# A change to a kernel

A Trainium2 kernel in raw Bass. Each change is traced through the code before it is run; then its result is given, and at the end why.

## The inputs

From the reference program:

~~~python
kernel_name = 'mk_seq_preln_d1_jaxref_r8_34f60e'
_drawn_inputs = setup_inputs
def setup_inputs(seed: int=0):
    np.random.seed(seed)
    _w = jnp.asarray
    def _L0_attn_setup():
        import jax, jax.numpy as jnp
        import numpy as np
        EPS = 1e-05
        NUM_HEADS = 16
        FEATURE_DIM = 16
        CHUNK = 64
        def _phi(x):
            f = x.shape[-1]
            return (x[..., :, None] * x[..., None, :]).reshape(*x.shape[:-1], f * f)
        key = jax.random.key(seed)
        ks = jax.random.split(key, 5)
        b, l, d = (4, 256, 128)
        h, f = (NUM_HEADS, FEATURE_DIM)
        hd = d // h
        scale = 0.02
        return {'hidden_states': jax.random.normal(ks[0], (b, l, d), jnp.float32), 'Wq': jax.random.normal(ks[1], (d, h * f), jnp.float32) * scale, 'Wk': jax.random.normal(ks[2], (d, h * f), jnp.float32) * scale, 'Wv': jax.random.normal(ks[3], (d, h * hd), jnp.float32) * scale, 'Wo': jax.random.normal(ks[4], (h * hd, d), jnp.float32) * scale}
    _L0_attn_in = _L0_attn_setup()
    def _L0_ffn_setup():
        import jax, jax.numpy as jnp
        import numpy as np
        B, S, D, E, K = (4, 256, 128, 8, 2)
        H = 4 * D
        key = jax.random.key(seed)
        ks = jax.random.split(key, 4)
        sc = lambda n: 1.0 / np.sqrt(n)
        return {'x': jax.random.normal(ks[0], (B, S, D), jnp.float32), 'gate_w': jax.random.normal(ks[1], (D, E), jnp.float32) * sc(D), 'gate_b': jnp.zeros((E,), jnp.float32), 'w1': jax.random.normal(ks[2], (E, D, H), jnp.float32) * sc(D), 'b1': jnp.zeros((E, H), jnp.float32), 'w2': jax.random.normal(ks[3], (E, H, D), jnp.float32) * sc(H), 'b2': jnp.zeros((E, D), jnp.float32)}
    _L0_ffn_in = _L0_ffn_setup()
    _d = {'L0_attn_hidden_states': _L0_attn_in['hidden_states'], 'L0_attn_Wq': _L0_attn_in['Wq'], 'L0_attn_Wk': _L0_attn_in['Wk'], 'L0_attn_Wv': _L0_attn_in['Wv'], 'L0_attn_Wo': _L0_attn_in['Wo'], 'L0_ffn_gate_w': _L0_ffn_in['gate_w'], 'L0_ffn_gate_b': _L0_ffn_in['gate_b'], 'L0_ffn_w1': _L0_ffn_in['w1'], 'L0_ffn_b1': _L0_ffn_in['b1'], 'L0_ffn_w2': _L0_ffn_in['w2'], 'L0_ffn_b2': _L0_ffn_in['b2']}
    _x0 = _d['L0_attn_hidden_states']
    _d['L0_attn_hidden_states'] = jax.random.normal(jax.random.fold_in(jax.random.key(seed), 1), (16, 256, 128), dtype=_x0.dtype)
    del _x0
    return _d
def setup_inputs(seed=0):
    import zlib
    import numpy as np
    out = dict(_drawn_inputs(seed))
    spreads = {'L0_ffn_gate_b': (0.0, 0.1), 'L0_ffn_b1': (0.0, 0.1), 'L0_ffn_b2': (0.0, 0.1)}
    factors = {}
    for name, (base, spread) in spreads.items():
        noise = np.random.default_rng([zlib.crc32(name.encode()), seed]).standard_normal(out[name].shape)
        drawn = base * np.exp(spread * noise) if base else spread * noise
        out[name] = jnp.asarray(drawn.astype(out[name].dtype))
    for name, factor in factors.items():
        out[name] = (out[name] * factor).astype(out[name].dtype)
    return out
~~~

## The kernel

This version passes the check below. Parts that the changes do not touch are left out, as marked.

~~~python
import numpy as np
import concourse.bass as bass
from concourse import mybir
from contextlib import ExitStack
class Turn:
    def __init__(self, n, lap, slot):
        self.n, self.lap, self.slot = n, lap, slot
def turn(offset, ring, total, lap=None):
    if lap is None:
        return Turn(offset, offset // ring, offset % ring) if 0 <= offset < total else None
    return Turn(lap * ring + offset, lap + offset // ring, offset % ring)
def after(engine, semaphore, count):
    if not (isinstance(count, int) and count <= 0):
        engine.wait_ge(semaphore, count)
def wait_apart(engine, semaphore, count, met):
    if not isinstance(count, int):
        count = engine.to_reg(count)
    engine.wait_ge(*met)
    engine.wait_ge(semaphore, count)
def attention_moe_kernel(nc, x, Wq, Wk, Wv, Wo, gate_w, gate_b, w1, b1, w2, b2, out):
    fp32 = mybir.dt.float32
    bf16 = mybir.dt.bfloat16
    i32 = mybir.dt.int32
    ALU = mybir.AluOpType
    ACT = mybir.ActivationFunctionType
    AX = mybir.AxisListType
    NB, L, D = x.shape
    P = 128
    NTK = L // P
    H, F, HD = 16, 16, 8
    E, _, FF = w1.shape
    FC = FF // P
    TOK = NB * L
    LN_EPS = 1e-5
    ATT_EPS = 1e-5
    TINY = 1e-30
    Q_SCALE = float(F) ** -0.5
    HG = P // F
    NG = H // HG
    PARTS = 3
    K_SLOTS = (0, 0, 0, 1, 1, 2)
    Q_SLOTS = (0, 1, 2, 0, 1, 0)
    SLOTS = len(K_SLOTS)
    KS = SLOTS * F
    GROUPS = 4
    GH = H // GROUPS
    STRIP = 32
    SUB = 16
    REGION = TOK + P
    ROWW = 2 * D + 4
    IDCOL = 2 * D
    NOWHERE = TOK
    TILES = TOK // P + E - 1
    RING = 4
    region = nc.dram_tensor("expert_rows", (E * REGION + P, ROWW), fp32, kind="Internal").ap()
    scratch = nc.dram_tensor("qk_parts", (2, 2, PARTS, H, F, L), bf16, kind="Internal").ap()
    ctx = ExitStack()
    with ctx:
        def sb(name, shape, dt=fp32):
            return ctx.enter_context(nc.sbuf_tensor(name, shape, dt))
        def sem(name):
            return ctx.enter_context(nc.semaphore(name))
# ... lines 63 to 73 left out
        before = sb("before", [P, P], bf16)
        ones = sb("ones", [P, P], bf16)
# ... lines 76 to 80 left out
        token = sb("token", [P, NTK])
        base = sb("base", [P, E])
# ... lines 83 to 103 left out
        row = [sb(f"row{i}", [P, NTK, ROWW]) for i in range(2)]
# ... lines 105 to 110 left out
        logit = sb("logit", [P, NTK, E])
        top = sb("top", [P, NTK])
        shifted = sb("shifted", [P, NTK, E])
        expo = sb("expo", [P, NTK, E])
        esum = sb("esum", [P, NTK])
        rsum = sb("rsum", [P, NTK])
        score = sb("score", [P, NTK, E])
        gap = sb("gap", [P, NTK, E, E])
        ahead = sb("ahead", [P, NTK, E, E])
        rank = sb("rank", [P, NTK, E])
        key0 = sb("key0", [P, NTK, E])
        key = sb("key", [P, NTK, E])
        chosen = sb("chosen", [P, NTK])
        onehot = sb("onehot", [P, NTK, E], bf16)
        picked = sb("picked", [P, NTK, E])
        weight = sb("weight", [P, NTK])
        place = sb("place", [P, NTK, E])
        placed = sb("placed", [P, NTK, E])
        nth = sb("nth", [P, NTK])
        slot_i = [sb(f"slot_i{i}", [P, NTK], i32) for i in range(2)]
        count = sb("count", [1, E])
        count_i = sb("count_i", [1, E], i32)
        ntile_f = sb("ntile_f", [1, E])
        ntile_i = sb("ntile_i", [1, E], i32)
        cum = [sb(f"cum{i}", [1, E]) for i in range(4)]
        passed = sb("passed", [1, TILES, E])
# ... lines 137 to 141 left out
        t_row = sb("t_row", [1, TILES])
        row_i = sb("row_i", [1, TILES], i32)
        expert_i = sb("expert_i", [1, TILES], i32)
        xr = [sb(f"xr{i}", [P, ROWW]) for i in range(RING)]
        xwT = [sb(f"xwT{i}", [P, P]) for i in range(2)]
        hb = [sb(f"hb{i}", [P, FF]) for i in range(2)]
        hT = [sb(f"hT{i}", [P, FF]) for i in range(2)]
        x2b = [sb(f"x2b{i}", [P, D]) for i in range(2)]
        token_of = [sb(f"token_of{i}", [P, 1], i32) for i in range(RING)]
        y_sb = [sb(f"y_sb{i}", [P, D]) for i in range(RING)]
        bank = [ctx.enter_context(nc.psum_tensor(f"bank{i}", [P, 512], fp32)) for i in range(8)]
        score_bank = bank[0:3]
        av_bank = bank[3:5]
        p5, p6, p7 = bank[5], bank[6], bank[7]
        up_bank = bank[0:2]
        xw_bank = bank[2]
        hT_bank = bank[3:5]
        down_bank = bank[5:7]
        attn_w = sem("attn_w")
        moe_w = sem("moe_w")
        pads_in = sem("pads_in")
        pool_const = sem("pool_const")
        pool_step = sem("pool_step")
        dve_const = sem("dve_const")
        x_ln_in = [sem(f"x_ln_in{i}") for i in range(2)]
        x_res_in = [sem(f"x_res_in{i}") for i in range(2)]
# ... lines 168 to 186 left out
        av_done = sem("av_done")
        u_ready = sem("u_ready")
        tu_done = sem("tu_done")
        den_step = sem("den_step")
# ... lines 191 to 193 left out
        wo_done = sem("wo_done")
        x2_ready = sem("x2_ready")
        ln2_step = sem("ln2_step")
        ln2_stats = sem("ln2_stats")
        ln2_var = sem("ln2_var")
        ln2_rstd = sem("ln2_rstd")
        x2n_ready = sem("x2n_ready")
        tx_done = sem("tx_done")
        x2nT_ready = sem("x2nT_ready")
        gate_done = sem("gate_done")
        logit_ready = sem("logit_ready")
        gap_ready = sem("gap_ready")
        shifted_ready = sem("shifted_ready")
        expo_ready = sem("expo_ready")
        route_step = sem("route_step")
        onehot_ready = sem("onehot_ready")
        prefix_done = sem("prefix_done")
        prefix_read = sem("prefix_read")
        row_ready = sem("row_ready")
        rows_out = [sem(f"rows_out{i}") for i in range(2)]
        table_step = sem("table_step")
        counts_ready = sem("counts_ready")
        table_ready = sem("table_ready")
        xr_in = [sem(f"xr_in{i}") for i in range(RING)]
        xwt_done = sem("xwt_done")
        xwT_ready = sem("xwT_ready")
        up_done = sem("up_done")
        hb_ready = sem("hb_ready")
        ht_done = sem("ht_done")
        hT_ready = sem("hT_ready")
        down_done = sem("down_done")
        x2b_ready = sem("x2b_ready")
        y_ready = sem("y_ready")
        y_out = [sem(f"y_out{i}") for i in range(RING)]
        ROUTE_STEPS = 15
        consts = (pool_const, 2)
        ATTN_WEIGHTS = 6 * 16
        MOE_WEIGHTS = 4 * 16
        PERIODS = NB + 5
        LOOP_FROM, LOOP_LAPS = 5, (NB - 7) // 2
        def periods(engine, period):
            def item_at(p, lap=None):
                return lambda lag, total=NB: turn(p - lag, 2, total, lap)
            for p in range(-1, LOOP_FROM):
                period(item_at(p))
            with engine.Fori(0, LOOP_LAPS) as lap:
                for p in range(LOOP_FROM, LOOP_FROM + 2):
                    period(item_at(p, lap))
            for p in range(LOOP_FROM + 2 * LOOP_LAPS, PERIODS):
                period(item_at(p))
        def upto(count):
            return min(count, NB) if isinstance(count, int) else count
        def steps(engine, step):
            def item_at(s, lap=None):
                return lambda lag: turn(s - lag, RING, TILES, lap)
# ... lines 249 to 258 left out
        def _(sp):
# ... lines 260 to 267 left out
            def load_x(b):
                after(sp, xn_ready, b.n - 1)
                sp.dma_start(x_ln[b.slot][:, :, :], x_tiles(b)).then_inc(x_ln_in[b.slot], 16)
            def load_residual(b):
                after(sp, x2_ready, b.n - 1)
                sp.dma_start(x_res[b.slot][:, :, :], x_tiles(b)).then_inc(x_res_in[b.slot], 16)
            def x_tiles(b):
                return x[bass.ds(b.n, 1)].rearrange("a (j p) d -> p (a j) d", p=P)
            def store_parts(b, o):
                wait_apart(sp, low_ready[o], b.n + 1, consts)
                if o == 0:
                    after(sp, stack_in[b.slot], 16 * 2 * SLOTS * b.lap)
                sp.dma_start(scratch[b.slot, o].rearrange("a (g h) f t -> (h f) a g t", g=NG),
                             parts[o][b.slot][:, :, :].rearrange("p a (g t) -> p a g t", g=NG)
                             ).then_inc(parts_out[b.slot], 16)
# ... lines 283 to 287 left out
            def period(at):
                if (b := at(1)):
                    load_stacks(b)
                if (b := at(-2)):
                    load_x(b)
                if (b := at(3)):
                    load_residual(b)
                if (b := at(0)):
                    store_parts(b, 0)
                    store_parts(b, 1)
# ... lines 298 to 300 left out
            for e in range(E):
                n = sp.value_load(count_i[0:1, e:e + 1], min_val=0, max_val=TOK)
                sp.dma_start(region[bass.ds(n + e * REGION, P), :], pad_rows[:, :]).then_inc(pads_in, 16)
            for i in range(2):
                sp.wait_ge(rows_out[i], 16 * NTK * (NB // 2))
            sp.wait_ge(pads_in, 16 * (E + 1))
            sp.wait_ge(table_ready, 1)
            def load_tile(t):
                after(sp, xwt_done, t.n - RING + 1)
                after(sp, x2b_ready, t.n - RING + 1)
                at_row = sp.value_load(row_i[0:1, bass.ds(t.n, 1)], min_val=0, max_val=E * REGION)
                sp.dma_start(xr[t.slot][:, :], region[bass.ds(at_row, P), :]).then_inc(xr_in[t.slot], 16)
# ... lines 313 to 322 left out
        def _(act):
            act.wait_ge(pool_const, 1)
            act.dma_start(region[E * REGION:E * REGION + P, :], pad_rows[:, :]).then_inc(pads_in, 16)
            def load_experts(p):
                if p == 1:
# ... lines 328 to 338 left out
            def square(b, g):
                for k in range(3):
                    act.wait_ge(scored, 12 * b.n + 3 * g + k + 1)
                    if k == 0:
                        after(act, av_done, GROUPS * (b.n - 1) + g + 1)
                    nc.scalar.activation(scores[g][:, k, :, :].rearrange("p h t -> p (h t)"),
                                         score_bank[k][:, :], ACT.Square, scale=Q_SCALE).then_inc(squared, 1)
            def exponent(b):
                act.wait_ge(shifted_ready, b.n + 1)
                after(act, onehot_ready, b.n)
                nc.scalar.activation(expo[:, :, :], shifted[:, :, :], ACT.Exp).then_inc(expo_ready, 1)
            def copy_xnT(b):
                act.wait_ge(tn_done, b.n + 1)
                after(act, v_done, b.n - 1)
                nc.scalar.copy(xnT[b.slot][:, :], p6[:, 0:L]).then_inc(xnT_ready, 1)
            def high(b, o):
                act.wait_ge(proj_done[o], b.n + 1)
                after(act, parts_out[b.slot], 32 * b.lap)
                nc.scalar.copy(parts[o][b.slot][:, 0, :], (p6, p5)[o][:, :]).then_inc(high_ready[o], 1)
            def middle(b, o):
                act.wait_ge(rest_ready[o], b.n + 1)
                nc.scalar.copy(parts[o][b.slot][:, 1, :], rest[o][:, :]).then_inc(mid_ready[o], 1)
            def copy_u(b, g):
                act.wait_ge(av_done, GROUPS * b.n + 2 * g + 2)
                after(act, tu_done, b.n)
                nc.scalar.copy(u_sb[g][:, :], av_bank[g][:, 0:L]).then_inc(u_ready, 1)
            def copy_oT(b):
                act.wait_ge(to_done, b.n + 1)
                after(act, wo_done, b.n)
                nc.scalar.copy(oT[:, :], p7[:, 0:L]).then_inc(oT_ready, 1)
            def copy_x2nT(b):
                act.wait_ge(tx_done, b.n + 1)
                after(act, gate_done, b.n)
                nc.scalar.copy(x2nT[:, :], p6[:, 0:L]).then_inc(x2nT_ready, 1)
            def period(at):
                new, core, late, tail, route, nxt = at(0), at(2), at(3), at(4), at(5), at(-1)
                if core:
                    square(core, 0)
                if new:
                    high(new, 0)
                if route:
                    exponent(route)
                if core:
                    square(core, 1)
                if new:
                    middle(new, 0)
                    high(new, 1)
                if late:
                    copy_u(late, 1)
                if core:
                    square(core, 2)
                if new:
                    middle(new, 1)
                if tail:
                    copy_x2nT(tail)
                if core:
                    square(core, 3)
                if nxt:
                    copy_xnT(nxt)
                if late:
                    copy_oT(late)
                if core:
                    copy_u(core, 0)
                if new and isinstance(new.n, int):
                    load_experts(new.n)
# ... lines 404 to 412 left out
            def copy_xwT(t):
                act.wait_ge(xwt_done, t.n + 1)
                after(act, up_done, t.n - 1)
                nc.scalar.copy(xwT[t.slot % 2][:, :], xw_bank[:, 0:P]).then_inc(xwT_ready, 1)
# ... lines 417 to 419 left out
        def _(pool):
            nc.gpsimd.memset(pad_rows[:, :], 0.0).then_inc(pool_step, 1)
            nc.gpsimd.memset(ident[:, :], 0.0)
            nc.gpsimd.memset(before[:, :], 1.0)
            nc.gpsimd.memset(ones[:, :], 1.0)
            nc.gpsimd.memset(minus_half[:, :], -0.5)
            nc.gpsimd.memset(ties[:, :, :], -TINY)
            nc.gpsimd.memset(base[:, :], -float(REGION)).then_inc(pool_step, 1)
            pool.wait_ge(pool_step, 2)
            nc.gpsimd.memset(pad_rows[:, IDCOL:IDCOL + 1].bitcast(i32), NOWHERE).then_inc(pool_const, 1)
            nc.gpsimd.affine_select(out=ident[:, :], in_=ident[:, :], compare_op=ALU.not_equal, fill=1.0,
                                    base=0, pattern=[[-1, P]], channel_multiplier=1)
# ... lines 432 to 436 left out
            nc.gpsimd.iota(tile_i[:, :], pattern=[[1, TILES]], base=0, channel_multiplier=0)
            nc.gpsimd.iota(token_i[:, :], pattern=[[P, NTK]], base=0, channel_multiplier=1).then_inc(pool_step, 1)
            pool.wait_ge(pool_step, 3)
            nc.gpsimd.tensor_copy(number1[:, :], number1_i[:, :])
            nc.gpsimd.tensor_copy(tile_no[:, :], tile_i[:, :])
            nc.gpsimd.tensor_copy(token[:, :], token_i[:, :]).then_inc(pool_const, 1)
            def mask(b, g):
                for k, of in ((0, 1), (2, 3)):
                    wait_apart(pool, squared, 12 * b.n + 3 * g + of, consts)
                    nc.gpsimd.affine_select(out=scores[g][:, k, :, :], in_=scores[g][:, k, :, :],
                                            compare_op=ALU.is_ge, fill=0.0, base=0,
                                            pattern=[[0, GH], [1, P]], channel_multiplier=-1).then_inc(masked, 1)
            def reciprocal_root(b, mv, ve, rstd, stats, var, done):
                wait_apart(pool, stats, b.n + 1, consts)
                nc.gpsimd.tensor_scalar_add(ve[:, :], mv[:, :, 1], LN_EPS).then_inc(var, 1)
                pool.wait_ge(var, b.n + 1)
                nc.gpsimd.tensor_tensor(rstd[:, :], ve[:, :], minus_half[:, :], ALU.pow).then_inc(done, 1)
            def compare(b):
                pool.wait_ge(logit_ready, b.n + 1)
                after(pool, onehot_ready, b.n)
                for j in range(NTK):
                    last = nc.gpsimd.tensor_tensor(gap[:, j, :, :], logit[:, j, :].unsqueeze(1).broadcast_to([P, E, E]),
                                                   logit[:, j, :].unsqueeze(2).broadcast_to([P, E, E]), ALU.subtract)
                last.then_inc(gap_ready, 1)
            def scatter(b):
                wait_apart(pool, row_ready, b.n + 1, consts)
                for j in range(NTK):
                    nc.gpsimd.indirect_dma_start(
                        out=region, out_offset=bass.IndirectOffsetOnAxis(ap=slot_i[b.slot][:, j:j + 1], axis=0),
                        in_=row[b.slot][:, j, :], in_offset=None).then_inc(rows_out[b.slot], 16)
            def norm1(b):
                reciprocal_root(b, mv1, ve1, rstd1, ln1_stats, ln1_var, ln1_rstd)
            def period(at):
                core, tail, route, nxt = at(2), at(4), at(5), at(-1)
                if core:
                    mask(core, 0)
                if route:
                    compare(route)
                if tail:
                    reciprocal_root(tail, mv2, ve2, rstd2, ln2_stats, ln2_var, ln2_rstd)
                if nxt:
                    norm1(nxt)
                if core:
                    mask(core, 1)
                    mask(core, 2)
                if route:
                    scatter(route)
                if core:
                    mask(core, 3)
# ... lines 486 to 488 left out
            def add_bias(t):
# ... lines 490 to 496 left out
                nc.gpsimd.tensor_copy(token_of[t.slot][:, :],
                                      xr[t.slot][:, IDCOL:IDCOL + 1].bitcast(i32)).then_inc(x2b_ready, 1)
            def scatter_out(t):
                wait_apart(pool, y_ready, t.n + 1, consts)
                nc.gpsimd.indirect_dma_start(
                    out=out.rearrange("b l d -> (b l) d"),
                    out_offset=bass.IndirectOffsetOnAxis(ap=token_of[t.slot][:, 0:1], axis=0),
                    in_=y_sb[t.slot][:, :], in_offset=None,
                    bounds_check=TOK - 1, oob_is_err=False).then_inc(y_out[t.slot], 16)
            def step(at):
                if (t := at(0)):
                    add_bias(t)
                if (t := at(2)):
                    scatter_out(t)
            steps(pool, step)
        @block.vector
        def _(dve):
            for i in range(2):
                nc.vector.memset(v_ext[i][:, :, :, :, :], 0.0)
                nc.vector.memset(row[i][:, :, :], 0.0).then_inc(dve_const, 1)
            dve.wait_ge(dve_const, 2)
            for i in range(2):
# ... lines 519 to 529 left out
            def norm1_stats(b):
                dve.wait_ge(x_ln_in[b.slot], 16 * (b.lap + 1))
                norm_stats(b, x_ln[b.slot], stats1, mv1, ln1_step, ln1_stats)
            def norm1_apply(b):
                dve.wait_ge(ln1_rstd, b.n + 1)
                after(dve, tn_done, b.n)
                for j in range(NTK):
                    ins = nc.vector.tensor_scalar(xn[:, j, :], x_ln[b.slot][:, j, :], mv1[:, j, 0:1],
                                                  rstd1[:, j:j + 1], ALU.subtract, ALU.mult)
                ins.then_inc(xn_ready, 1)
            def split(b, o):
                dve.wait_ge(high_ready[o], b.n + 1)
                nc.vector.tensor_tensor(rest[o][:, :], (p6, p5)[o][:, :], parts[o][b.slot][:, 0, :],
                                        ALU.subtract).then_inc(rest_ready[o], 1)
            def low(b, o):
                dve.wait_ge(mid_ready[o], b.n + 1)
                nc.vector.tensor_tensor(parts[o][b.slot][:, 2, :], rest[o][:, :], parts[o][b.slot][:, 1, :],
                                        ALU.subtract).then_inc(low_ready[o], 1)
            def place_v(b):
                dve.wait_ge(v_done, b.n + 1)
                after(dve, av_done, GROUPS * (b.n - 1))
                for r in range(2):
                    ins = nc.vector.tensor_copy(
                        v_ext[b.slot][:, :, r, :, SUB * r:SUB * r + HD],
                        p5[:, 0:NTK * H * HD].rearrange("p (j x r d) -> p j x r d", j=NTK, r=2, d=HD)[:, :, :, r, :])
                ins.then_inc(v_ready, 1)
            def divide(b):
                dve.wait_ge(tu_done, b.n + 1)
                heads = p5[:, :].rearrange("p (j h w) -> p j h w", h=HG, w=SUB)
                nc.vector.tensor_scalar_add(den[:, :, :], heads[:, :, :, HD], ATT_EPS).then_inc(den_step, 1)
                dve.wait_ge(den_step, 2 * b.n + 1)
                nc.vector.reciprocal(rden[:, :, :], den[:, :, :]).then_inc(den_step, 1)
                dve.wait_ge(den_step, 2 * b.n + 2)
                after(dve, to_done, b.n)
                nc.vector.tensor_tensor(o_sb[:, :, :, :].rearrange("p j g (h d) -> p (j g) h d", d=HD),
                                        heads[:, :, :, 0:HD],
                                        rden[:, :, :].unsqueeze(3).broadcast_to([P, NG * NTK, HG, HD]),
                                        ALU.mult).then_inc(o_ready, 1)
            def residual(b):
                dve.wait_ge(wo_done, b.n + 1)
                dve.wait_ge(x_res_in[b.slot], 16 * (b.lap + 1))
                after(dve, rows_out[b.slot], 16 * NTK * b.lap)
                nc.vector.tensor_tensor(row[b.slot][:, :, D:2 * D],
                                        p7[:, 0:NTK * D].rearrange("p (j d) -> p j d", j=NTK),
                                        x_res[b.slot][:, :, :], ALU.add).then_inc(x2_ready, 1)
                dve.wait_ge(x2_ready, b.n + 1)
                norm_stats(b, row[b.slot][:, :, D:2 * D], stats2, mv2, ln2_step, ln2_stats)
            def norm2_apply(b):
                dve.wait_ge(ln2_rstd, b.n + 1)
                after(dve, tx_done, b.n - 1)
                for j in range(NTK):
                    ins = nc.vector.tensor_scalar(x2n[b.slot][:, j, :], row[b.slot][:, j, D:2 * D],
                                                  mv2[:, j, 0:1], rstd2[:, j:j + 1], ALU.subtract, ALU.mult)
                ins.then_inc(x2n_ready, 1)
            def wide(ap):
                return ap.unsqueeze(2).broadcast_to([P, NTK, E])
            def shared(ap):
                return ap.unsqueeze(1).broadcast_to([P, NTK, E])
            def route_logits(b):
                dve.wait_ge(gate_done, b.n + 1)
                nc.vector.tensor_tensor(logit[:, :, :], p7[:, 0:NTK * E].rearrange("p (j e) -> p j e", j=NTK),
                                        shared(gb_sb[:, :]), ALU.add).then_inc(logit_ready, 1)
                dve.wait_ge(logit_ready, b.n + 1)
                nc.vector.reduce_max(top[:, :], logit[:, :, :], AX.X).then_inc(route_step, 1)
                dve.wait_ge(route_step, ROUTE_STEPS * b.n + 1)
                nc.vector.tensor_tensor(shifted[:, :, :], logit[:, :, :], wide(top[:, :]),
                                        ALU.subtract).then_inc(shifted_ready, 1)
            def stepped(b, k, ins):
                ins.then_inc(route_step, 1)
                dve.wait_ge(route_step, ROUTE_STEPS * b.n + k)
            def route_choice(b):
                dve.wait_ge(expo_ready, b.n + 1)
                stepped(b, 2, nc.vector.reduce_sum(esum[:, :], expo[:, :, :], AX.X))
                stepped(b, 3, nc.vector.reciprocal(rsum[:, :], esum[:, :]))
                stepped(b, 4, nc.vector.tensor_tensor(score[:, :, :], expo[:, :, :], wide(rsum[:, :]), ALU.mult))
                stepped(b, 5, nc.vector.scalar_tensor_tensor(out=key0[:, :, :], in0=score[:, :, :], scalar=0.0,
                                                          in1=shared(number1[:, :]), op0=ALU.is_gt, op1=ALU.mult))
                dve.wait_ge(gap_ready, b.n + 1)
                stepped(b, 6, nc.vector.tensor_tensor(ahead[:, :, :, :], gap[:, :, :, :],
                                                   ties[:, :, :].unsqueeze(1).broadcast_to([P, NTK, E, E]),
                                                   ALU.is_ge))
                stepped(b, 7, nc.vector.reduce_sum(rank[:, :, :], ahead[:, :, :, :], AX.X))
                stepped(b, 8, nc.vector.scalar_tensor_tensor(out=key[:, :, :], in0=rank[:, :, :], scalar=1.5,
                                                          in1=key0[:, :, :], op0=ALU.is_lt, op1=ALU.mult))
                stepped(b, 9, nc.vector.reduce_max(chosen[:, :], key[:, :, :], AX.X))
                after(dve, prefix_done, b.n)
                nc.vector.tensor_tensor(onehot[:, :, :], key[:, :, :], wide(chosen[:, :]),
                                        ALU.is_equal).then_inc(onehot_ready, 1)
            def route_row(b):
                dve.wait_ge(onehot_ready, b.n + 1)
                stepped(b, 10, nc.vector.tensor_tensor(picked[:, :, :], onehot[:, :, :], score[:, :, :], ALU.mult))
                stepped(b, 11, nc.vector.reduce_sum(weight[:, :], picked[:, :, :], AX.X))
                for j in range(NTK):
                    nc.vector.tensor_scalar(row[b.slot][:, j, 0:D], x2n[b.slot][:, j, :], weight[:, j:j + 1], None,
                                            ALU.mult)
                nc.vector.tensor_copy(row[b.slot][:, :, IDCOL].bitcast(i32), token[:, :])
                stepped(b, 12, nc.vector.tensor_scalar_add(token[:, :], token[:, :], float(L)))
            def route_place(b):
                dve.wait_ge(prefix_done, b.n + 1)
                nc.vector.tensor_tensor(place[:, :, :], p7[:, 0:NTK * E].rearrange("p (j e) -> p j e", j=NTK),
                                        shared(base[:, :]), ALU.add).then_inc(route_step, 1)
                dve.wait_ge(route_step, ROUTE_STEPS * b.n + 13)
                nc.vector.tensor_tensor(base[:, :], base[:, :], p7[:, NTK * E:(NTK + 1) * E],
                                        ALU.add).then_inc(prefix_read, 1)
                nc.vector.tensor_tensor(placed[:, :, :], onehot[:, :, :], place[:, :, :],
                                        ALU.mult).then_inc(route_step, 1)
                dve.wait_ge(route_step, ROUTE_STEPS * b.n + 14)
                nc.vector.reduce_sum(nth[:, :], placed[:, :, :], AX.X).then_inc(route_step, 1)
                dve.wait_ge(route_step, ROUTE_STEPS * b.n + 15)
                nc.vector.scalar_tensor_tensor(out=slot_i[b.slot][:, :], in0=chosen[:, :], scalar=float(REGION),
                                               in1=nth[:, :], op0=ALU.mult, op1=ALU.add).then_inc(row_ready, 1)
            def period(at):
                new, vb, late, tail, route, nxt = at(0), at(1), at(3), at(4), at(5), at(-1)
                if route:
                    route_logits(route)
                if new:
                    split(new, 0)
                if tail:
                    residual(tail)
                if nxt:
                    norm1_stats(nxt)
                if new:
                    low(new, 0)
                    split(new, 1)
                if tail:
                    norm2_apply(tail)
                if nxt:
                    norm1_apply(nxt)
                if new:
                    low(new, 1)
                if route:
                    route_choice(route)
                if late:
                    divide(late)
                if route:
                    route_row(route)
                    route_place(route)
                if vb:
                    place_v(vb)
            periods(dve, period)
            ts = [0]
            def tabled(ins):
                ts[0] += 1
                ins.then_inc(table_step, 1)
                dve.wait_ge(table_step, ts[0])
            dve.wait_ge(prefix_read, NB)
            tabled(nc.vector.tensor_scalar_add(count[:, :], base[0:1, :], float(REGION)))
            nc.vector.tensor_copy(count_i[:, :], count[:, :]).then_inc(counts_ready, 1)
            tabled(nc.vector.tensor_scalar(ntile_f[:, :], count[:, :], 1.0 / P,
                                            (P - 1) / P - 0.5 + 0.5 / P, ALU.mult, ALU.add))
            tabled(nc.vector.tensor_copy(ntile_i[:, :], ntile_f[:, :]))
            tabled(nc.vector.tensor_copy(cum[0][:, :], ntile_i[:, :]))
            for k in range(3):
                d = 1 << k
                nc.vector.tensor_copy(cum[k + 1][:, 0:d], cum[k][:, 0:d])
                tabled(nc.vector.tensor_tensor(cum[k + 1][:, d:E], cum[k][:, d:E], cum[k][:, 0:E - d], ALU.add))
            per_tile = cum[3][:, :].unsqueeze(1).broadcast_to([1, TILES, E])
            tabled(nc.vector.tensor_tensor(passed[:, :, :],
                                            tile_no[:, :].unsqueeze(2).broadcast_to([1, TILES, E]),
                                            per_tile, ALU.is_ge))
            nc.vector.reduce_sum(tile_e[:, :], passed[:, :, :], AX.X)
            tabled(nc.vector.tensor_tensor(passed_c[:, :, :], passed[:, :, :], per_tile, ALU.mult))
            tabled(nc.vector.reduce_max(first[:, :], passed_c[:, :, :], AX.X))
            nc.vector.tensor_tensor(local[:, :], tile_no[:, :], first[:, :], ALU.subtract)
            tabled(nc.vector.tensor_scalar(e_row[:, :], tile_e[:, :], float(REGION), None, ALU.mult))
            tabled(nc.vector.scalar_tensor_tensor(out=t_row[:, :], in0=local[:, :], scalar=float(P),
                                                   in1=e_row[:, :], op0=ALU.mult, op1=ALU.add))
            nc.vector.tensor_scalar(row_i[:, :], t_row[:, :], float(E * REGION), None, ALU.min)
            nc.vector.tensor_scalar(expert_i[:, :], tile_e[:, :], float(E - 1), None,
                                    ALU.min).then_inc(table_ready, 1)
            dve.wait_ge(table_ready, 1)
            dve.wait_ge(moe_w, MOE_WEIGHTS)
            def step(at):
                if (t := at(0)):
# ... lines 704 to 706 left out
                    nc.vector.tensor_tensor(hb[t.slot % 2][:, :], up_bank[t.slot % 2][:, :],
                                            b1_sb[:, bass.ds(e * FF, FF)], ALU.add).then_inc(hb_ready, 1)
                if (t := at(2)):
                    dve.wait_ge(down_done, t.n + 1)
                    dve.wait_ge(x2b_ready, t.n + 1)
                    after(dve, y_out[t.slot], 16 * t.lap)
                    nc.vector.tensor_tensor(y_sb[t.slot][:, :], down_bank[t.slot % 2][:, 0:D],
                                            x2b[t.slot % 2][:, :], ALU.add).then_inc(y_ready, 1)
            steps(dve, step)
        @block.tensor
        def _(pe):
            def mm(o, l, r, start=True, stop=True):
                return nc.tensor.matmul(o, lhsT=l, rhs=r, start=start, stop=stop)
            def transpose(o, i):
                return nc.tensor.transpose(o, i, ident[:, :])
            def score(b, g):
                if g == 0:
                    pe.wait_ge(stack_in[b.slot], 16 * 2 * SLOTS * (b.lap + 1))
                qs, ks = stack[0][b.slot], stack[1][b.slot]
                for k, (kt, qt) in enumerate(((0, 0), (0, 1), (1, 1))):
                    after(pe, squared, 12 * b.n + 3 * (g - 1) + k + 1)
                    for c in range(GH):
                        h = HG * (g // 2) + 2 * c + g % 2
                        last = mm(score_bank[k][:, c * P:(c + 1) * P], ks[:, h, kt * P:(kt + 1) * P],
                                  qs[:, h, qt * P:(qt + 1) * P])
                    last.then_inc(scored, 1)
            def weigh(b, g):
                gg, r = g // 2, g % 2
                pe.wait_ge(masked, 8 * b.n + 2 * g + 2)
                if g == 0:
                    pe.wait_ge(v_ready, b.n + 1)
                if r == 0:
                    after(pe, u_ready, 2 * (b.n - 1) + gg + 1)
                v = v_ext[b.slot]
                for c in range(GH):
                    mm(av_bank[gg][STRIP * c:STRIP * (c + 1), 0:L], v[:, 0, r, GH * gg + c, :],
                       scores[g][:, 0:2, c, :], start=r == 0, stop=False)
                for c in range(GH):
                    last = mm(av_bank[gg][STRIP * c:STRIP * (c + 1), P:L], v[:, 1, r, GH * gg + c, :],
                              scores[g][:, 2, c, :], start=False, stop=r == 1)
                last.then_inc(av_done, 1)
            def transpose_u(b):
                pe.wait_ge(u_ready, 2 * b.n + 2)
                after(pe, rest_ready[1], upto(b.n + 4))
                after(pe, v_ready, upto(b.n + 2))
                for g in range(NG):
                    for j in range(NTK):
                        c = j * NG + g
                        last = transpose(p5[:, c * P:(c + 1) * P], u_sb[g][:, j * P:(j + 1) * P])
                last.then_inc(tu_done, 1)
            def transpose_xn(b):
                pe.wait_ge(xn_ready, b.n + 1)
                after(pe, x2nT_ready, b.n - 4)
                after(pe, rest_ready[0], b.n)
                for j in range(NTK):
                    last = transpose(p6[:, j * P:(j + 1) * P], xn[:, j, :])
                last.then_inc(tn_done, 1)
            def project(b, o):
                pe.wait_ge(xnT_ready, b.n + 1)
                if o == 1:
                    after(pe, v_ready, b.n - 1)
                for g in range(NG):
                    last = mm((p6, p5)[o][:, g * L:(g + 1) * L], (wq_sb, wk_sb)[o][:, g * P:(g + 1) * P],
                              xnT[b.slot][:, :])
                last.then_inc(proj_done[o], 1)
            def project_v(b):
                after(pe, o_ready, b.n - 1)
                after(pe, rest_ready[1], upto(b.n + 2))
                for j in range(NTK):
                    last = mm(p5[:, j * P:(j + 1) * P], xnT[b.slot][:, j * P:(j + 1) * P], wv_sb[:, :])
                last.then_inc(v_done, 1)
            def transpose_o(b):
                pe.wait_ge(o_ready, b.n + 1)
                after(pe, logit_ready, b.n)
                for j in range(NTK):
                    last = transpose(p7[:, j * P:(j + 1) * P], o_sb[:, j, :, :].rearrange("p g n -> p (g n)"))
                last.then_inc(to_done, 1)
            def project_o(b):
                pe.wait_ge(oT_ready, b.n + 1)
                for j in range(NTK):
                    last = mm(p7[:, j * P:(j + 1) * P], oT[:, j * P:(j + 1) * P], wo_sb[:, :])
                last.then_inc(wo_done, 1)
            def transpose_x2n(b):
                pe.wait_ge(x2n_ready, b.n + 1)
                after(pe, rest_ready[0], upto(b.n + 5))
                for j in range(NTK):
                    last = transpose(p6[:, j * P:(j + 1) * P], x2n[b.slot][:, j, :])
                last.then_inc(tx_done, 1)
            def gate(b):
                pe.wait_ge(x2nT_ready, b.n + 1)
                after(pe, prefix_read, b.n)
                for j in range(NTK):
                    last = mm(p7[:, j * E:(j + 1) * E], x2nT[:, j * P:(j + 1) * P], gw_sb[:, :])
                last.then_inc(gate_done, 1)
            def prefix(b):
                pe.wait_ge(onehot_ready, b.n + 1)
                after(pe, x2_ready, upto(b.n + 2))
                mm(p7[:, 0:E], before[:, :], onehot[:, 0, :])
                mm(p7[:, E:2 * E], before[:, :], onehot[:, 1, :], stop=False)
                mm(p7[:, E:2 * E], ones[:, :], onehot[:, 0, :], start=False)
                mm(p7[:, 2 * E:3 * E], ones[:, :], onehot[:, 0, :], stop=False)
                mm(p7[:, 2 * E:3 * E], ones[:, :], onehot[:, 1, :], start=False).then_inc(prefix_done, 1)
            pe.wait_ge(pool_const, 2)
            pe.wait_ge(attn_w, ATTN_WEIGHTS)
            def period(at):
                new, vb, core, late, tail, route, nxt = at(0), at(1), at(2), at(3), at(4), at(5), at(-1)
                if core:
                    score(core, 0)
                if late:
                    weigh(late, 2)
                if tail:
                    project_o(tail)
                if new:
                    project(new, 0)
                if core:
                    score(core, 1)
                if late:
                    weigh(late, 3)
                if new:
                    project(new, 1)
                if core:
                    score(core, 2)
                    weigh(core, 0)
                if late:
                    transpose_u(late)
                if tail:
                    transpose_x2n(tail)
                if core:
                    score(core, 3)
                if route:
                    prefix(route)
                if core:
                    weigh(core, 1)
                if tail:
                    gate(tail)
                if vb:
                    project_v(vb)
                if nxt:
                    transpose_xn(nxt)
                if late:
                    transpose_o(late)
            periods(pe, period)
            pe.wait_ge(moe_w, MOE_WEIGHTS)
            pe.wait_ge(table_ready, 1)
            def transpose_xw(t):
                pe.wait_ge(xr_in[t.slot], 16 * (t.lap + 1))
                after(pe, xwT_ready, t.n)
                transpose(xw_bank[:, 0:P], xr[t.slot][:, 0:D]).then_inc(xwt_done, 1)
            def go_up(t):
                e = pe.value_load(expert_i[0:1, bass.ds(t.n, 1)], min_val=0, max_val=E - 1)
                pe.wait_ge(xwT_ready, t.n + 1)
                after(pe, hb_ready, t.n - 1)
                mm(up_bank[t.slot % 2][:, :], xwT[t.slot % 2][:, :],
                   w1_sb[:, bass.ds(e * FF, FF)]).then_inc(up_done, 1)
            def transpose_h(t):
                pe.wait_ge(hb_ready, t.n + 1)
                after(pe, hT_ready, t.n - 1)
                for c in range(FC):
                    last = transpose(hT_bank[t.slot % 2][:, c * P:(c + 1) * P], hb[t.slot % 2][:, c * P:(c + 1) * P])
                last.then_inc(ht_done, 1)
            def go_down(t):
# ... lines 868 to 870 left out
                for c in range(FC):
                    last = mm(down_bank[t.slot % 2][:, 0:D], hT[t.slot % 2][:, c * P:(c + 1) * P],
                              w2_sb[:, bass.ds(e * (FC * D) + c * D, D)], start=c == 0, stop=c == FC - 1)
                last.then_inc(down_done, 1)
# ... lines 875 to 885 left out
_INS = ['L0_attn_hidden_states', 'L0_attn_Wq', 'L0_attn_Wk', 'L0_attn_Wv', 'L0_attn_Wo', 'L0_ffn_gate_w',
        'L0_ffn_gate_b', 'L0_ffn_w1', 'L0_ffn_b1', 'L0_ffn_w2', 'L0_ffn_b2']
def kernel(**inputs):
# ... lines 889 to 894 left out
    for name in _INS:
        a = _np.ascontiguousarray(inputs[name])
        arrays[f"in_{name}"] = a
        args.append(nc.dram_tensor(f"in_{name}", a.shape, _mybir.dt.from_np(a.dtype), kind="ExternalInput").ap())
    shape = inputs[_INS[0]].shape
    args.append(nc.dram_tensor("out_0", shape, _mybir.dt.float32, kind="ExternalOutput").ap())
# ... lines 901 to 904 left out
~~~

## The check

Each version is built for the chip and then run in the instruction-level simulator with its race detector on. The run must end, and the outputs must be finite and agree with the reference within bounds. A version can fail by a data race, a semaphore race, a deadlock, NaN or inf, wrong values, a read of memory that it has not written, or a refusal by the build. The simulator fills memory that was never written with NaN and refuses most reads of bytes that still belong to an earlier tile.

## Change 1, to the kernel above

~~~diff
--- before.py
+++ after.py
@@ -152,6 +152,7 @@
         bank = [ctx.enter_context(nc.psum_tensor(f"bank{i}", [P, 512], fp32)) for i in range(8)]
         score_bank = bank[0:3]
         av_bank = bank[3:5]
+        prefix_bank = av_bank[1]
         p5, p6, p7 = bank[5], bank[6], bank[7]
         up_bank = bank[0:2]
         xw_bank = bank[2]
@@ -225,7 +226,7 @@
         x2b_ready = sem("x2b_ready")
         y_ready = sem("y_ready")
         y_out = [sem(f"y_out{i}") for i in range(RING)]
-        ROUTE_STEPS = 15
+        ROUTE_STEPS = 13
         consts = (pool_const, 2)
         ATTN_WEIGHTS = 6 * 16
         MOE_WEIGHTS = 4 * 16
@@ -380,11 +381,11 @@
                     exponent(route)
                 if core:
                     square(core, 1)
+                if late:
+                    copy_u(late, 1)
                 if new:
                     middle(new, 0)
                     high(new, 1)
-                if late:
-                    copy_u(late, 1)
                 if core:
                     square(core, 2)
                 if new:
@@ -615,39 +616,35 @@
                 after(dve, prefix_done, b.n)
                 nc.vector.tensor_tensor(onehot[:, :, :], key[:, :, :], wide(chosen[:, :]),
                                         ALU.is_equal).then_inc(onehot_ready, 1)
+            def route_place(b):
+                dve.wait_ge(prefix_done, b.n + 1)
+                nc.vector.tensor_tensor(place[:, :, :], prefix_bank[:, 0:NTK * E].rearrange("p (j e) -> p j e", j=NTK),
+                                        shared(base[:, :]), ALU.add).then_inc(route_step, 1)
+                dve.wait_ge(route_step, ROUTE_STEPS * b.n + 10)
+                nc.vector.tensor_tensor(base[:, :], base[:, :], prefix_bank[:, NTK * E:(NTK + 1) * E],
+                                        ALU.add).then_inc(prefix_read, 1)
+                nc.vector.tensor_tensor(picked[:, :, :], onehot[:, :, :], score[:, :, :], ALU.mult)
+                stepped(b, 11, nc.vector.tensor_tensor(placed[:, :, :], onehot[:, :, :], place[:, :, :], ALU.mult))
+                nc.vector.reduce_sum(weight[:, :], picked[:, :, :], AX.X)
+                stepped(b, 12, nc.vector.reduce_sum(nth[:, :], placed[:, :, :], AX.X))
+                nc.vector.scalar_tensor_tensor(out=slot_i[b.slot][:, :], in0=chosen[:, :], scalar=float(REGION),
+                                               in1=nth[:, :], op0=ALU.mult, op1=ALU.add)
             def route_row(b):
-                dve.wait_ge(onehot_ready, b.n + 1)
-                stepped(b, 10, nc.vector.tensor_tensor(picked[:, :, :], onehot[:, :, :], score[:, :, :], ALU.mult))
-                stepped(b, 11, nc.vector.reduce_sum(weight[:, :], picked[:, :, :], AX.X))
                 for j in range(NTK):
                     nc.vector.tensor_scalar(row[b.slot][:, j, 0:D], x2n[b.slot][:, j, :], weight[:, j:j + 1], None,
                                             ALU.mult)
-                nc.vector.tensor_copy(row[b.slot][:, :, IDCOL].bitcast(i32), token[:, :])
-                stepped(b, 12, nc.vector.tensor_scalar_add(token[:, :], token[:, :], float(L)))
-            def route_place(b):
-                dve.wait_ge(prefix_done, b.n + 1)
-                nc.vector.tensor_tensor(place[:, :, :], p7[:, 0:NTK * E].rearrange("p (j e) -> p j e", j=NTK),
-                                        shared(base[:, :]), ALU.add).then_inc(route_step, 1)
-                dve.wait_ge(route_step, ROUTE_STEPS * b.n + 13)
-                nc.vector.tensor_tensor(base[:, :], base[:, :], p7[:, NTK * E:(NTK + 1) * E],
-                                        ALU.add).then_inc(prefix_read, 1)
-                nc.vector.tensor_tensor(placed[:, :, :], onehot[:, :, :], place[:, :, :],
-                                        ALU.mult).then_inc(route_step, 1)
-                dve.wait_ge(route_step, ROUTE_STEPS * b.n + 14)
-                nc.vector.reduce_sum(nth[:, :], placed[:, :, :], AX.X).then_inc(route_step, 1)
-                dve.wait_ge(route_step, ROUTE_STEPS * b.n + 15)
-                nc.vector.scalar_tensor_tensor(out=slot_i[b.slot][:, :], in0=chosen[:, :], scalar=float(REGION),
-                                               in1=nth[:, :], op0=ALU.mult, op1=ALU.add).then_inc(row_ready, 1)
+                nc.vector.tensor_copy(row[b.slot][:, :, IDCOL].bitcast(i32), token[:, :]).then_inc(row_ready, 1)
+                stepped(b, 13, nc.vector.tensor_scalar_add(token[:, :], token[:, :], float(L)))
             def period(at):
                 new, vb, late, tail, route, nxt = at(0), at(1), at(3), at(4), at(5), at(-1)
-                if route:
-                    route_logits(route)
+                if tail:
+                    residual(tail)
                 if new:
                     split(new, 0)
-                if tail:
-                    residual(tail)
                 if nxt:
                     norm1_stats(nxt)
+                if route:
+                    route_choice(route)
                 if new:
                     low(new, 0)
                     split(new, 1)
@@ -657,15 +654,16 @@
                     norm1_apply(nxt)
                 if new:
                     low(new, 1)
-                if route:
-                    route_choice(route)
                 if late:
                     divide(late)
                 if route:
-                    route_row(route)
                     route_place(route)
+                if tail:
+                    route_logits(tail)
                 if vb:
                     place_v(vb)
+                if route:
+                    route_row(route)
             periods(dve, period)
             ts = [0]
             def tabled(ins):
@@ -737,6 +735,8 @@
                     pe.wait_ge(v_ready, b.n + 1)
                 if r == 0:
                     after(pe, u_ready, 2 * (b.n - 1) + gg + 1)
+                    if gg == 1:
+                        after(pe, prefix_read, b.n - 2)
                 v = v_ext[b.slot]
                 for c in range(GH):
                     mm(av_bank[gg][STRIP * c:STRIP * (c + 1), 0:L], v[:, 0, r, GH * gg + c, :],
@@ -794,18 +794,17 @@
                 last.then_inc(tx_done, 1)
             def gate(b):
                 pe.wait_ge(x2nT_ready, b.n + 1)
-                after(pe, prefix_read, b.n)
                 for j in range(NTK):
                     last = mm(p7[:, j * E:(j + 1) * E], x2nT[:, j * P:(j + 1) * P], gw_sb[:, :])
                 last.then_inc(gate_done, 1)
             def prefix(b):
                 pe.wait_ge(onehot_ready, b.n + 1)
-                after(pe, x2_ready, upto(b.n + 2))
-                mm(p7[:, 0:E], before[:, :], onehot[:, 0, :])
-                mm(p7[:, E:2 * E], before[:, :], onehot[:, 1, :], stop=False)
-                mm(p7[:, E:2 * E], ones[:, :], onehot[:, 0, :], start=False)
-                mm(p7[:, 2 * E:3 * E], ones[:, :], onehot[:, 0, :], stop=False)
-                mm(p7[:, 2 * E:3 * E], ones[:, :], onehot[:, 1, :], start=False).then_inc(prefix_done, 1)
+                after(pe, u_ready, upto(b.n + 3) * 2)
+                mm(prefix_bank[:, 0:E], before[:, :], onehot[:, 0, :])
+                mm(prefix_bank[:, E:2 * E], before[:, :], onehot[:, 1, :], stop=False)
+                mm(prefix_bank[:, E:2 * E], ones[:, :], onehot[:, 0, :], start=False)
+                mm(prefix_bank[:, 2 * E:3 * E], ones[:, :], onehot[:, 0, :], stop=False)
+                mm(prefix_bank[:, 2 * E:3 * E], ones[:, :], onehot[:, 1, :], start=False).then_inc(prefix_done, 1)
             pe.wait_ge(pool_const, 2)
             pe.wait_ge(attn_w, ATTN_WEIGHTS)
             def period(at):
@@ -829,13 +828,12 @@
                     weigh(core, 0)
                 if late:
                     transpose_u(late)
+                if route:
+                    prefix(route)
                 if tail:
                     transpose_x2n(tail)
                 if core:
                     score(core, 3)
-                if route:
-                    prefix(route)
-                if core:
                     weigh(core, 1)
                 if tail:
                     gate(tail)
~~~

### Trace

1. Diff in order.
- `prefix_bank = av_bank[1]`: an alias of bank 4.
- `ROUTE_STEPS` 15 to 13: every `route_step` target scales with it.
- ACT `period`: `copy_u(late, 1)` moves ahead of `middle(new, 0)` and `high(new, 1)`.
- DVE `route_place`: now before `route_row`, reads `prefix_bank`, takes over `picked` and `weight`, and uses steps 10, 11, 12. `slot_i` no longer increments anything.
- DVE `route_row`: its `onehot_ready` wait is gone, `row_ready` sits on the IDCOL copy, and the token add is step 13.
- DVE `period`: `residual` goes first, `route_choice` early, `route_logits` now takes `tail` after `route_place(route)`, and `route_row(route)` goes last.
- PE `weigh`: for gg 1, r 0, adds `after(pe, prefix_read, b.n - 2)`.
- PE `gate`: drops its `prefix_read` wait.
- PE `prefix`: writes bank 4 and waits on `u_ready` instead of `x2_ready`.
- PE `period`: `prefix(route)` moves between `transpose_u` and `transpose_x2n`; the two adjacent `if core` bodies merge.

2. Bank 4: can `prefix(b)` overwrite U before it is copied? In period p, route = p-5, late = p-3 and core = p-2. ACT issues `copy_u(p-3, 1)` and then `copy_u(p-2, 0)`. So `u_ready` reads 2*late+2 once bank 4 of late is copied, which is 2*(route+3). `after(pe, u_ready, upto(b.n + 3) * 2)` asks exactly that: 6 for route 0, 16 for route 5, and 32 for routes 13 to 15. The read of bank 4 is covered.

3. Can the next `weigh(late, 2)` overwrite unread prefix sums? In period p with b = p-3, the last prefix was for item p-6 = b-3, whose read gives `prefix_read` = b-2. The new wait matches: b=3 asks 1, b=15 asks 13. In periods 19 and 20 no late item exists. There `prefix(14)` waits for `onehot_ready` 15, issued on the strict FIFO DVE queue behind `route_place(13)`, with semaphore waits in between. Its `start` flags clear bank 4's bits, and the next `weigh` with r==0 starts afresh in each 32-partition quadrant, as the Trainium skill's PSUM page describes the zero region. No accumulation group of bank 4 is open across the prefix, because `weigh(late, 3)` is earlier on PE.

4. Bank 7 (p7) without the removed waits. Its occupants are now `transpose_o`, `project_o` and `gate`. `project_o(b)` waits `oT_ready` b+1, so the transposes have been copied. `gate(b)` waits `x2nT_ready` b+1, which descends through `tx_done`, `x2n_ready`, `ln2_rstd` and the stats from `x2_ready`, hence after residual's read. `transpose_o(late)` waits `logit_ready` >= late, met by `route_logits(tail)` since tail+1 = late. The removed `prefix_read` and `x2_ready` waits ordered p7's other uses against a prefix that is no longer there.

5. Single-buffered `logit` and `shifted`: `route_logits(tail)` rewrites them in period p while Pool and ACT use item route. `route_choice(route)`, earlier on DVE, waits `expo_ready` route+1 and `gap_ready` route+1. Both readers have finished.

6. Data of `route_place` and `route_row`. `onehot` is read after `prefix_done` b+1, and PE waited for `onehot_ready` b+1 before it. `weight` is reduced ahead of the `nth` reduce, whose step 12 is waited on, with DVE a FIFO. `slot_i` precedes the instruction carrying `row_ready` on that same queue. `x2n[route.slot]` differs from tail's slot, so `norm2_apply(tail)` does not touch it before `route_row`.

7. Number of `route_step` increments per item: top gives 1; `route_choice` steps 2 to 9 give 8; place gives 1; steps 11, 12 and 13 give 3. The total is 13, equal to the constant. But is the order of increments the order the targets assume? The unchanged `route_logits` has `reduce_max(top...).then_inc(route_step, 1)` and then `dve.wait_ge(route_step, ROUTE_STEPS * b.n + 1)`. That target assumes all 13 increments of item b-1 have come first.

8. Run by hand.
- Period 4: tail = 0, no route. Top makes the count 1, target 13*0+1 = 1: passes.
- Period 5 (loop lap 0, first body): route = 0, tail = 1. `route_choice(0)` takes the count from 1 to 9, its targets 2 to 9 being met.
- `route_place(0)`: place makes 10, target 10; `placed` makes 11, target 11; `nth` makes 12, target 12.
- `route_logits(1)`: top makes 13. Target 13*1+1 = 14.
- The missing increment is `stepped(b, 13, ... token ...)` in `route_row(0)`, which stands after `route_logits(tail)` and `place_v(vb)` on the same DVE stream.

DVE therefore waits for an increment that only its own later instruction supplies.

9. Could another line supply the 14th? In the printed code `route_step` is incremented only by the top reduce, `stepped` and `route_place`. `norm_stats`, partly left out, is handed `ln1_step`/`ln2_step` and `ln1_stats`/`ln2_stats`, and no call passes it `route_step`. Under the old order `route_logits(route)` opened the next item only after all the previous steps; that property is lost.

10. Does DVE reach this wait in period 5? `residual(1)` needs `project_o(1)`, early on PE. `route_choice(0)` needs `exponent(0)` and `compare(0)`, whose inputs date from period 4. `low(new, 0)` needs `middle`, behind `copy_u(2, 1)`, whose `weigh(2, 3)` is earlier on PE. `divide` needs `transpose_u`, which needs `split(new, 1)`, already issued by DVE. `route_place` needs `prefix(0)`, behind `transpose_u` and fed by `onehot`. `gate(1)` does not need anything later on DVE. The wait is reached, and the others starve: PE's `transpose_o(2)` lacks `logit_ready` only until the logit add, but the next period's `split` and `low` never come.

11. Weighing: the bank move is ordered by the new `u_ready` and `prefix_read` waits, and no earlier race is seen. The certain fault is the self-wait of DVE in period 5, count 13 against target 14, independent of timing. The forecast is a deadlock.

Verdict before the run: it deadlocks (chance of passing: 3 in 100).

### Result

The version deadlocked.

~~~text
DeadlockException: Deadlock detected!
simulate(): machine quiescent with 38 timeline(s) still parked — deadlock:
  Core 0: DVE waits for an instruction of its own.
  The program has branches, so an instruction said to be still to come may never run.
  Core 0: DVE is stuck at I-2610 (TensorTensor, kernel.py:596): route_step (Sem157) is 13 and must be >= 14. DVE I-25
~~~

## Trying a fix

Step 8 found it: the message's DVE wait on route_step, 13 where 14 is needed, is the `shifted` subtract of `route_logits(1)`. With `top` on `route_step` and these targets, step 13 of each item must precede the next item's `top`. Moving the ID copy and token add into `route_place` supplies that and keeps the new period order.

~~~diff
--- before.py
+++ after.py
@@ -630,10 +630,11 @@
                 nc.vector.scalar_tensor_tensor(out=slot_i[b.slot][:, :], in0=chosen[:, :], scalar=float(REGION),
                                                in1=nth[:, :], op0=ALU.mult, op1=ALU.add)
+                nc.vector.tensor_copy(row[b.slot][:, :, IDCOL].bitcast(i32), token[:, :])
+                stepped(b, 13, nc.vector.tensor_scalar_add(token[:, :], token[:, :], float(L)))
             def route_row(b):
                 for j in range(NTK):
-                    nc.vector.tensor_scalar(row[b.slot][:, j, 0:D], x2n[b.slot][:, j, :], weight[:, j:j + 1], None,
-                                            ALU.mult)
-                nc.vector.tensor_copy(row[b.slot][:, :, IDCOL].bitcast(i32), token[:, :]).then_inc(row_ready, 1)
-                stepped(b, 13, nc.vector.tensor_scalar_add(token[:, :], token[:, :], float(L)))
+                    ins = nc.vector.tensor_scalar(row[b.slot][:, j, 0:D], x2n[b.slot][:, j, :], weight[:, j:j + 1], None,
+                                                  ALU.mult)
+                ins.then_inc(row_ready, 1)
             def period(at):
                 new, vb, late, tail, route, nxt = at(0), at(1), at(3), at(4), at(5), at(-1)
~~~

All 13 increments of an item now precede the next `top`, so `route_logits(1)` finds 14. `row_ready` moves to the last row multiply, behind the ID copy and `slot_i` on DVE. Pool waits longer in `scatter(route)`, but nothing DVE needs before it comes from `mask(core, 3)`. The remaining risk is a race on bank 4 or 7 that the deadlock hid; the traced waits appear to cover both. Chance of passing: 88 in 100.

The patched version passed the check.

The run confirms that the self-wait is gone and that nothing behind it fails in the simulator; the patched version was not run on a chip. The patch cures the fault: each item's 13 steps now come before the next item's maximum. The bank move passed only together with the rest. The printed code shows no second place to mend.

## Why change 1 failed

The rule comes from the code: a target `ROUTE_STEPS * b.n + k` on one counter counts increments and does not name them, so it means step k of item b only if the steps come item by item on the vector stream. In the starting kernel, `route_logits(route)` opened each item behind all steps of the item before. The Trainium skill's hang page names an unsatisfiable semaphore wait as a cause of hangs, and a chip's vector stream would stop here too (not run).

The trace in hindsight. The forecast was right. Step 8 decided it, and its count agrees with the message. Step 7 had already named the broken assumption, that the total of 13 agrees while the order of increments does not. Step 9 has one slip of description: it calls `norm_stats` partly left out, while its whole definition is among the omitted lines. The step rested on the printed call arguments; the message confirms that no 14th increment arrived. The deadlock also confirms step 10's claim that the wait is reached. The claims about the move to bank 4 (steps 2 and 3) are not settled by the first run, which stopped early; the patched version keeps those lines and completes in the simulator.

To carry over. When software pipelining moves one part of an item's chain ahead of the previous item's tail on the same engine, replay every shared counter whose target is a per-item constant times the index: a matching total per item is not enough, the increments must also come in item order, or the targets must be recounted for the new order.
